# A change to a kernel

A Trainium2 kernel in raw Bass. Each change is traced through the code before it is run; then its result is given, and at the end why.

## The inputs

From the reference program:

~~~python
kernel_name = 'mk_adj_resnorm_d2_adj_r2_b9aadf'
_drawn_inputs = setup_inputs
def setup_inputs(seed: int=0):
    np.random.seed(seed)
    _w = jnp.asarray
    def _rec_inputs():
        import jax
        import jax.numpy as jnp
        _gk = jax.random.key(seed)
        x = 7.22e-05 + 1 * jax.random.normal(jax.random.fold_in(_gk, 1), (16, 512, 256), jnp.float32)
        _a = jax.random.bernoulli(jax.random.fold_in(_gk, 2), 0.00390625, (16, 512, 512))
        _a = jnp.logical_or(_a, jnp.swapaxes(_a, -1, -2))
        _a = jnp.logical_or(_a, jnp.eye(512, dtype=bool))
        _af = _a.astype(jnp.float32)
        _af = _af * jax.random.uniform(jax.random.fold_in(_gk, 3), (16, 512, 512), jnp.float32, 0.05, 1)
        adj = _af
        return (x, adj)
    x, adj = _rec_inputs()
    def _L0_gnn_setup():
        import jax, jax.numpy as jnp
        import numpy as np
        key = jax.random.key(seed)
        k1, k2, k3 = jax.random.split(key, 3)
        B, N, F, D = (8, 1024, 256, 256)
        x = jax.random.normal(k1, (B, N, F), dtype=jnp.float32)
        a = jax.random.uniform(k2, (B, N, N), dtype=jnp.float32)
        kernel = jax.random.normal(k3, (F, D), dtype=jnp.float32) * (1.0 / np.sqrt(F))
        return {'x': x, 'a': a, 'kernel': kernel}
    _L0_gnn_all = _L0_gnn_setup()
    _L0_gnn_in = {k: v for k, v in _L0_gnn_all.items() if k in ('kernel',)}
    del _L0_gnn_all
    def _L1_gnn_setup():
        import jax, jax.numpy as jnp
        import numpy as np
        B, N, D = (8, 1024, 256)
        key = jax.random.key(seed)
        ks = jax.random.split(key, 8)
        scale = 0.5 / np.sqrt(D)
        x = jax.random.normal(ks[0], (B, N, D), dtype=jnp.float32)
        adj = jax.random.uniform(ks[1], (B, N, N), dtype=jnp.float32)
        Wq_w = jax.random.normal(ks[2], (D, D), dtype=jnp.float32) * scale
        Wk_w = jax.random.normal(ks[3], (D, D), dtype=jnp.float32) * scale
        Wv_w = jax.random.normal(ks[4], (D, D), dtype=jnp.float32) * scale
        Wq_b = jnp.zeros((D,), dtype=jnp.float32)
        Wk_b = jnp.zeros((D,), dtype=jnp.float32)
        Wv_b = jnp.zeros((D,), dtype=jnp.float32)
        return {'x': x, 'adj': adj, 'Wq_w': Wq_w, 'Wq_b': Wq_b, 'Wk_w': Wk_w, 'Wk_b': Wk_b, 'Wv_w': Wv_w, 'Wv_b': Wv_b}
    _L1_gnn_all = _L1_gnn_setup()
    _L1_gnn_in = {k: v for k, v in _L1_gnn_all.items() if k in ('Wq_w', 'Wq_b', 'Wk_w', 'Wk_b', 'Wv_w', 'Wv_b')}
    del _L1_gnn_all
    return {'x': x, 'adj': adj, 'L0_gnn_kernel': _L0_gnn_in['kernel'], 'L1_gnn_Wq_w': _L1_gnn_in['Wq_w'], 'L1_gnn_Wq_b': _L1_gnn_in['Wq_b'], 'L1_gnn_Wk_w': _L1_gnn_in['Wk_w'], 'L1_gnn_Wk_b': _L1_gnn_in['Wk_b'], 'L1_gnn_Wv_w': _L1_gnn_in['Wv_w'], 'L1_gnn_Wv_b': _L1_gnn_in['Wv_b']}
def setup_inputs(seed=0):
    import zlib
    import numpy as np
    out = dict(_drawn_inputs(seed))
    spreads = {'L1_gnn_Wq_b': (0.0, 0.1), 'L1_gnn_Wk_b': (0.0, 0.1), 'L1_gnn_Wv_b': (0.0, 0.1)}
    factors = {}
    for name, (base, spread) in spreads.items():
        noise = np.random.default_rng([zlib.crc32(name.encode()), seed]).standard_normal(out[name].shape)
        drawn = base * np.exp(spread * noise) if base else spread * noise
        out[name] = jnp.asarray(drawn.astype(out[name].dtype))
    for name, factor in factors.items():
        out[name] = (out[name] * factor).astype(out[name].dtype)
    return out
~~~

## The kernel

This version passes the check below. Parts that the changes do not touch are left out, as marked.

~~~python
import concourse.bass as bass
from concourse import mybir
from contextlib import ExitStack
P = 128
GRAPHS = 16
NODES = 512
FEATURES = 256
BLOCKS = NODES // P
CHUNKS = FEATURES // P
HALF = NODES // 2
VCOLS = FEATURES + 2
BANK = 512
EPS = 1e-5
def build(nc, x, adj_t, w0, wq_bq, wk, wv_t, bq_rep, bk_col, bv_rep, identity, out):
    f32, f32r = mybir.dt.float32, mybir.dt.float32r
    ALU, ACT, AX = mybir.AluOpType, mybir.ActivationFunctionType, mybir.AxisListType
    with ExitStack() as ctx:
        def sbuf(name, shape, dtype=f32):
            return ctx.enter_context(nc.sbuf_tensor(name, shape, dtype))
        def sem(name):
            return ctx.enter_context(nc.semaphore(name))
        adj = sbuf("adj", [P, 2, BLOCKS, NODES])
        xin = sbuf("xin", [P, 2, BLOCKS, FEATURES])
        adj_h = sbuf("adj_h", [P, BLOCKS, NODES], f32r)
        adj_l = sbuf("adj_l", [P, BLOCKS, NODES], f32r)
        x_h = sbuf("x_h", [P, BLOCKS, FEATURES], f32r)
        x_l = sbuf("x_l", [P, BLOCKS, FEATURES], f32r)
        t_h = sbuf("t_h", [P, 2, CHUNKS, HALF], f32r)
        t_l = sbuf("t_l", [P, 2, CHUNKS, HALF], f32r)
        r = sbuf("r", [P, BLOCKS, FEATURES])
# ... lines 31 to 36 left out
        v_h = sbuf("v_h", [P, BLOCKS, VCOLS], f32r)
        v_l = sbuf("v_l", [P, BLOCKS, VCOLS], f32r)
# ... lines 39 to 41 left out
        wgt_h = sbuf("wgt_h", [P, BLOCKS, NODES], f32r)
        wgt_l = sbuf("wgt_l", [P, BLOCKS, NODES], f32r)
        u = sbuf("u", [P, BLOCKS, FEATURES])
        yout = sbuf("yout", [P, 2, BLOCKS, FEATURES])
# ... lines 46 to 58 left out
        rstd2 = sbuf("rstd2", [P, BLOCKS])
        shift2 = sbuf("shift2", [P, BLOCKS])
# ... lines 61 to 76 left out
        psum = ctx.enter_context(nc.psum_tensor("psum", [P, 8, BANK], f32))
        Y_BANK = [0, 1]
        V_BANK = 2
        S_BANK = [6, 7, 0, 1]
        T_BANK = [2, 3]
        O_BANK = [4, 5]
        X1T_BANK = [4, 5]
        Q_BANK = [6, 7, 3, 2]
        FOLD_BANK = [0, 1]
        BIAS_BANK = 6
        x_in = [sem("x_in0"), sem("x_in1")]
        adj_in = [sem("adj_in0"), sem("adj_in1")]
        adj0_in = [sem(f"adj0_in{k}") for k in range(BLOCKS)]
        stored = [sem("stored0"), sem("stored1")]
        last_stored = [sem("last_stored0"), sem("last_stored1")]
        w0_in, wk_in, wq_in, wv_in, bv_in, id_in = (
# ... lines 93 to 95 left out
        fold_mm, bias_mm, bias_out = sem("fold_mm"), sem("bias_mm"), sem("bias_out")
        wqkh_out, wqkl_out = sem("wqkh_out"), sem("wqkl_out")
        wvc_out, wvh_out, wvl_out = sem("wvc_out"), sem("wvh_out"), sem("wvl_out")
        xh_out, xl_out = sem("xh_out"), sem("xl_out")
        adjh_out, adjl_out = sem("adjh_out"), sem("adjl_out")
        t_mm, th_out, tl_out = sem("t_mm"), sem("th_out"), sem("tl_out")
        o_mm, r_out = sem("o_mm"), sem("r_out")
# ... lines 103 to 105 left out
        shift1_out, x1_out, x1_out_act = sem("shift1_out"), sem("x1_out"), sem("x1_out_act")
        x1b_out = sem("x1b_out")
        x1t_mm, x1th_out, x1tl_out = sem("x1t_mm"), sem("x1th_out"), sem("x1tl_out")
        y_mm, yh_out, yl_out = sem("y_mm"), sem("yh_out"), sem("yl_out")
        v_mm, vh_out, vl_out = sem("v_mm"), sem("vh_out"), sem("vl_out")
        c_out = sem("c_out")
        s_mm, exp_out = sem("s_mm"), sem("exp_out")
        wgt_out, wgth_out, wgtl_out = sem("wgt_out"), sem("wgth_out"), sem("wgtl_out")
        q_mm, rsum_out, u_out = sem("q_mm"), sem("rsum_out"), sem("u_out")
        mv2_out, var2_out, rstd2_out, shift2_out = sem("mv2_out"), sem("var2_out"), sem("rstd2_out"), sem("shift2_out")
        norm_out = sem("norm_out")
        def reach(engine, semaphore, i, m, each, nth):
            value = m * each + nth
            if isinstance(i, int):
                if i * each + value > 0:
                    engine.wait_ge(semaphore, i * each + value)
            else:
                engine.wait_ge(semaphore, i * each + value)
        def reach_dma(engine, by_parity, i, m, earlier=0):
            value = 16 * (m // 2 + 1 - earlier)
            if isinstance(i, int):
                if 8 * i + value > 0:
                    engine.wait_ge(by_parity[m % 2], 8 * i + value)
            else:
                engine.wait_ge(by_parity[m % 2], i * 8 + value)
        def exists(i, m):
            return not isinstance(i, int) or 0 <= i + m < GRAPHS
        def is_first(i, m):
            return isinstance(i, int) and i + m == 0
        def is_last(i, m):
            return isinstance(i, int) and i + m == GRAPHS - 1
        def each_turn(engine, turn):
            for b in range(-1, 2):
                turn(0, b)
            with engine.Fori(1, GRAPHS // 2 - 1) as pair:
                for m in range(2):
                    turn(pair * 2, m)
            for b in range(GRAPHS - 2, GRAPHS + 1):
                turn(0, b)
        def graph(dram, i, m):
            return dram[bass.ds(i + m, 1), :, :].rearrange("g p n -> (g p) n")
        def passes(high, low, moving_high, moving_low):
            return ((high, moving_high), (high, moving_low), (low, moving_high))
        def low_last(high, low, moving_high, moving_low):
            return ([(high, mv, c) for c in range(CHUNKS) for mv in (moving_high, moving_low)]
                    + [(low, moving_high, c) for c in range(CHUNKS)])
        block = ctx.enter_context(nc.Block())
        @block.sync
        def _(sp):
            def load_x(i, m):
                sp.dma_start(xin[:, m % 2].rearrange("p k f -> p (k f)"), graph(x, i, m)).then_inc(x_in[m % 2], 16)
            def store_pair(pair):
                cols = slice(2 * pair * FEATURES, 2 * (pair + 1) * FEATURES)
                sp.dma_start(out[GRAPHS - 1, :, cols],
                             yout[:, (GRAPHS - 1) % 2, 2 * pair:2 * pair + 2, :].rearrange("p k f -> p (k f)")
                             ).then_inc(last_stored[pair], 16)
            def load_adj(i, m):
                sp.dma_start(adj[:, m % 2].rearrange("p k n -> p (k n)"), graph(adj_t, i, m)).then_inc(adj_in[m % 2], 16)
            load_x(0, 0)
            for k in range(BLOCKS):
                sp.dma_start(adj[:, 0, k, :], adj_t[0, :, k * NODES:(k + 1) * NODES]).then_inc(adj0_in[k], 16)
            for tile, dram, loaded in ((w0_f, w0, w0_in), (wk_f, wk, wk_in), (wq_f, wq_bq, wq_in), (wv_f, wv_t, wv_in)):
                sp.dma_start(tile[:, :, :].rearrange("p k f -> p (k f)"), dram).then_inc(loaded, 16)
            sp.dma_start(ident[:, :], identity).then_inc(id_in, 16)
            sp.dma_start(bkc[:, :], bk_col).then_inc(bk_in, 16)
            sp.dma_start(bqr[:, :, :].rearrange("p k f -> p (k f)"), bq_rep).then_inc(bqr_in, 16)
            sp.dma_start(bv[:, :], bv_rep).then_inc(bv_in, 16)
            load_x(0, 1)
            load_adj(0, 1)
            def turn(i, m):
                if exists(i, m) and exists(i, m + 2):
                    reach(sp, r_out, i, m, 2, 2)
                    load_x(i, m + 2)
                if exists(i, m - 1):
                    if is_last(i, m - 1):
                        sp.wait_ge(norm_out, 2 * GRAPHS)
                        store_pair(1)
                    else:
                        reach(sp, norm_out, i, m - 1, 2, 2)
                        sp.dma_start(graph(out, i, m - 1), yout[:, (m - 1) % 2].rearrange("p k f -> p (k f)")
                                     ).then_inc(stored[(m - 1) % 2], 16)
                if exists(i, m) and exists(i, m + 2):
                    reach(sp, wgt_out, i, m, 4, 4)
                    load_adj(i, m + 2)
                if is_last(i, m):
                    sp.wait_ge(norm_out, 2 * GRAPHS - 1)
                    store_pair(0)
            each_turn(sp, turn)
            sp.wait_ge(stored[0], 16 * GRAPHS // 2)
            sp.wait_ge(stored[1], 16 * (GRAPHS // 2 - 1))
            for pair in range(2):
                sp.wait_ge(last_stored[pair], 16)
        @block.tensor
        def _(pe):
            def fold_weights():
                pe.wait_ge(wk_in, 16)
                pe.wait_ge(wq_in, 16)
                for c in range(CHUNKS):
                    for o in range(CHUNKS):
                        last = nc.tensor.matmul(psum[:, FOLD_BANK[c], 0:VCOLS], wk_f[:, o, c * P:(c + 1) * P],
                                                wq_f[:, o, :], start=(o == 0), stop=(o == CHUNKS - 1))
                last.then_inc(fold_mm, 1)
            def fold_biases():
                pe.wait_ge(bk_in, 16)
                pe.wait_ge(bqr_in, 16)
                for c in range(CHUNKS):
                    for o in range(CHUNKS):
                        nc.tensor.matmul(psum[:, BIAS_BANK, c:c + 1], wq_f[:, o, c * P:(c + 1) * P], bkc[:, o:o + 1],
                                         start=(o == 0), stop=(o == CHUNKS - 1))
                for o in range(CHUNKS):
                    last = nc.tensor.matmul(psum[:, BIAS_BANK, CHUNKS:CHUNKS + 1], bqr[:, o, :], bkc[:, o:o + 1],
                                            start=(o == 0), stop=(o == CHUNKS - 1))
                last.then_inc(bias_mm, 1)
# ... lines 219 to 230 left out
            def make_v(i, m):
                reach(pe, u_out, i, m - 1, 4, 4)
                for k in range(BLOCKS):
                    rows = slice(k * P, (k + 1) * P)
                    for n, (st, mv, c) in enumerate(low_last(x1t_h, x1t_l, wv_h, wv_l)):
                        last = nc.tensor.matmul(psum[:, V_BANK + k, 0:VCOLS], st[:, c, rows], mv[:, c, :],
                                                start=(n == 0), stop=(n == 3 * CHUNKS - 1))
                    if k % 2:
                        last.then_inc(v_mm, 1)
            def make_scores(i, m):
                reach(pe, yh_out, i, m, 2, 2)
                reach(pe, yl_out, i, m, 2, 2)
                for k in range(BLOCKS):
                    rows = slice(k * P, (k + 1) * P)
                    for n, (st, mv, c) in enumerate(low_last(y_h, y_l, x1t_h, x1t_l)):
                        last = nc.tensor.matmul(psum[:, S_BANK[k], :], st[:, c, rows], mv[:, c, :],
                                                start=(n == 0), stop=(n == 3 * CHUNKS - 1))
                    last.then_inc(s_mm, 1)
            def make_t(i, m):
                reach(pe, xh_out, i, m, 1, 1)
                reach(pe, xl_out, i, m, 1, 1)
                reach(pe, vl_out, i, m - 1, 2, 2)
                for half in range(2):
                    nodes = slice(half * HALF, (half + 1) * HALF)
                    for f in range(CHUNKS):
                        cols = slice(f * P, (f + 1) * P)
                        for k in range(BLOCKS):
                            if half == 0 and f == 0:
                                reach(pe, adjh_out, i, m, 4, k + 1)
                                reach(pe, adjl_out, i, m, 4, k + 1)
                            for n, (st, mv) in enumerate(passes(x_h, x_l, adj_h, adj_l)):
                                last = nc.tensor.matmul(psum[:, T_BANK[half], f * HALF:(f + 1) * HALF],
                                                        st[:, k, cols], mv[:, k, nodes],
                                                        start=(k == 0 and n == 0), stop=(k == BLOCKS - 1 and n == 2))
                    last.then_inc(t_mm, 1)
            def make_o(i, m):
                for half in range(2):
                    reach(pe, th_out, i, m, 2, half + 1)
                    for k in range(2):
                        rows = slice(k * P, (k + 1) * P)
                        for n, (st, mv, c) in enumerate(low_last(t_h, t_l, w0_h, w0_l)):
                            if k == 0 and n == 2 * CHUNKS:
                                reach(pe, tl_out, i, m, 2, half + 1)
                            last = nc.tensor.matmul(psum[:, O_BANK[half], k * FEATURES:(k + 1) * FEATURES],
                                                    st[:, half, c, rows], mv[:, c, :],
                                                    start=(n == 0), stop=(n == 3 * CHUNKS - 1))
                    last.then_inc(o_mm, 1)
            def make_attention(i, m, q):
                if q == 0:
                    reach(pe, vh_out, i, m, 2, 2)
                    reach(pe, vl_out, i, m, 2, 2)
                rows = slice(q * P, (q + 1) * P)
                for k in range(BLOCKS):
                    if q == 0:
                        reach(pe, wgth_out, i, m, 4, k + 1)
                        reach(pe, wgtl_out, i, m, 4, k + 1)
                    for n, (st, mv) in enumerate(passes(wgt_h, wgt_l, v_h, v_l)):
                        last = nc.tensor.matmul(psum[:, Q_BANK[q], 0:VCOLS], st[:, k, rows], mv[:, k, :],
                                                start=(k == 0 and n == 0), stop=(k == BLOCKS - 1 and n == 2))
                last.then_inc(q_mm, 1)
            def make_x1t(i, m):
                for k in range(BLOCKS):
                    if k % 2 == 0:
                        reach(pe, x1_out, i, m, 2, k // 2 + 1)
                    else:
                        reach(pe, x1_out_act, i, m, 2, k // 2 + 1)
                    for c in range(CHUNKS):
                        last = nc.tensor.transpose(psum[:, X1T_BANK[c], k * P:(k + 1) * P],
                                                   x1[:, k, c * P:(c + 1) * P], ident[:, :])
                last.then_inc(x1t_mm, 1)
            def turn(i, m):
                if exists(i, m):
                    if is_first(i, m):
                        pe.wait_ge(wqkh_out, 1)
                        pe.wait_ge(wqkl_out, 1)
                    make_y(i, m)
                    if is_first(i, m):
                        pe.wait_ge(wvh_out, 1)
                        pe.wait_ge(wvl_out, 1)
                    make_v(i, m)
                    make_scores(i, m)
                if exists(i, m + 1):
                    make_t(i, m + 1)
                    if is_first(i, m + 1):
                        pe.wait_ge(w0h_out, 1)
                        pe.wait_ge(w0l_out, 1)
                    make_o(i, m + 1)
                    if is_first(i, m + 1):
                        fold_weights()
                if exists(i, m):
                    for q in range(3):
                        make_attention(i, m, q)
                if exists(i, m + 1):
                    if is_first(i, m + 1):
                        pe.wait_ge(id_in, 16)
                    make_x1t(i, m + 1)
                    if is_first(i, m + 1):
                        fold_biases()
                if exists(i, m):
                    make_attention(i, m, 3)
            each_turn(pe, turn)
        @block.scalar
        def _(act):
            flat = lambda t: t[:, :, :].rearrange("p a b -> p (a b)")
            nc.scalar.preload_act_table(ACT.Exp)
            def split_x(i, m):
                reach_dma(act, x_in, i, m)
                nc.scalar.activation(flat(x_h), xin[:, m % 2].rearrange("p k f -> p (k f)"), ACT.Copy).then_inc(xh_out, 1)
            def split_adj(i, m, k):
                if is_first(i, m):
                    act.wait_ge(adj0_in[k], 16)
                elif k == 0:
                    reach_dma(act, adj_in, i, m, earlier=(m + 1) % 2)
                nc.scalar.activation(adj_h[:, k, :], adj[:, m % 2, k, :], ACT.Copy).then_inc(adjh_out, 1)
            split_x(0, 0)
            def normalise(i, m, pair):
                reach(act, shift2_out, i, m, 2, pair + 1)
                if pair == 0:
                    reach_dma(act, stored, i, m - 2)
                for k in (2 * pair, 2 * pair + 1):
                    last = nc.scalar.activation(yout[:, m % 2, k, :], u[:, k, :], ACT.Identity,
                                                bias=shift2[:, k:k + 1], scale=rstd2[:, k:k + 1])
                last.then_inc(norm_out, 1)
            def turn(i, m):
                now, after = exists(i, m), exists(i, m + 1)
                if after:
                    split_adj(i, m + 1, 0)
                    split_adj(i, m + 1, 1)
                for fo in range(CHUNKS):
                    if now:
                        if is_first(i, m) and fo == 0:
                            act.wait_ge(bias_out, 1)
                        reach(act, y_mm, i, m, 2, fo + 1)
                        nc.scalar.activation(y_h[:, fo, :], psum[:, Y_BANK[fo], :], ACT.Identity,
                                             bias=y_bias[:, fo:fo + 1]).then_inc(yh_out, 1)
                    if after:
                        split_adj(i, m + 1, 2 + fo)
                if is_first(i, m + 1):
                    act.wait_ge(w0_in, 16)
                    nc.scalar.activation(flat(w0_h), flat(w0_f), ACT.Copy).then_inc(w0h_out, 1)
                if now:
                    for pair in range(2):
                        reach(act, v_mm, i, m, 2, pair + 1)
                        nc.scalar.activation(v_h[:, 2 * pair:2 * pair + 2, 0:FEATURES],
                                             psum[:, V_BANK + 2 * pair:V_BANK + 2 * pair + 2, 0:FEATURES],
                                             ACT.Copy).then_inc(vh_out, 1)
                if exists(i, m - 1) and not is_last(i, m):
                    if not is_last(i, m - 1):
                        normalise(i, m - 1, 0)
                    normalise(i, m - 1, 1)
                def split_weights(k):
                    reach(act, wgt_out, i, m, 4, k + 1)
                    nc.scalar.activation(wgt_h[:, k, :], wgt[:, k, :], ACT.Copy).then_inc(wgth_out, 1)
# ... lines 384 to 392 left out
                if after:
                    for half in range(2):
                        reach(act, t_mm, i, m + 1, 2, half + 1)
                        nc.scalar.activation(t_h[:, half].rearrange("p c n -> p (c n)"), psum[:, T_BANK[half], :],
                                             ACT.Copy).then_inc(th_out, 1)
                if exists(i, m + 2) and exists(i, m + 1):
                    split_x(i, m + 2)
                if after:
                    for half in range(2):
                        k = 2 * half + 1
                        reach(act, shift1_out, i, m + 1, 2, half + 1)
                        nc.scalar.activation(x1[:, k, :], r[:, k, :], ACT.Identity, bias=shift1[:, k:k + 1],
                                             scale=mrstd1[:, k:k + 1]).then_inc(x1_out_act, 1)
                if is_first(i, m + 1):
                    act.wait_ge(fold_mm, 1)
                    nc.scalar.activation(wqk_h[:, :, :], psum[:, 0:2, 0:FEATURES], ACT.Copy).then_inc(wqkh_out, 1)
                    act.wait_ge(wvc_out, 1)
                    nc.scalar.activation(flat(wv_h), flat(wv_f), ACT.Copy).then_inc(wvh_out, 1)
                if after:
                    reach(act, x1t_mm, i, m + 1, 1, 1)
# ... lines 413 to 420 left out
        def _(dve):
# ... lines 422 to 425 left out
            nc.vector.memset(as32(v_h[:, :, FEATURES + 1:VCOLS]), 0.0)
            nc.vector.memset(as32(v_l[:, :, FEATURES:VCOLS]), 0.0)
            def find_mask(i, m):
                reach_dma(dve, x_in, i, m)
                nc.vector.tensor_reduce(xmax[:, :], xin[:, m % 2], AX.X, ALU.max,
                                        apply_absolute_value=True).then_inc(mask_max, 1)
                reach(dve, mask_max, i, m, 1, 1)
                nc.vector.tensor_scalar(mask[:, :], xmax[:, :], 0.0, None, ALU.is_gt).then_inc(mask_out, 1)
            def add_attention(i, m, queries):
                for q in queries:
                    reach(dve, q_mm, i, m, 4, q + 1)
                    nc.vector.reciprocal(rsum[:, q:q + 1], psum[:, Q_BANK[q], FEATURES:FEATURES + 1]).then_inc(rsum_out, 1)
                if queries[0] == 0:
                    reach(dve, x1b_out, i, m, 1, 1)
                for q in queries:
                    reach(dve, rsum_out, i, m, 4, q + 1)
                    nc.vector.scalar_tensor_tensor(u[:, q, :], psum[:, Q_BANK[q], 0:FEATURES], rsum[:, q:q + 1],
                                                   x1b[:, q, :], ALU.mult, ALU.add).then_inc(u_out, 1)
            def sum_statistics(i, m, queries):
                for q in queries:
                    reach(dve, u_out, i, m, 4, q + 1)
                    nc.vector.bn_stats(stats2[:, q, :], u[:, q, :])
            def find_variances(i, m, pairs):
                dve.drain()
                for pair in pairs:
                    for q in (2 * pair, 2 * pair + 1):
                        last = nc.vector.bn_aggr(mv2[:, q, :], stats2[:, q, :])
                    last.then_inc(mv2_out, 1)
                for pair in pairs:
                    blocks = slice(2 * pair, 2 * pair + 2)
                    reach(dve, mv2_out, i, m, 2, pair + 1)
                    nc.vector.tensor_scalar(var2[:, blocks], mv2[:, blocks, 1], EPS, None, ALU.add).then_inc(var2_out, 1)
            def find_shift(i, m, pair):
                blocks = slice(2 * pair, 2 * pair + 2)
                reach(dve, rstd2_out, i, m, 2, pair + 1)
                nc.vector.scalar_tensor_tensor(shift2[:, blocks], mv2[:, blocks, 0], -1.0, rstd2[:, blocks],
                                               ALU.mult, ALU.mult).then_inc(shift2_out, 1)
            def turn(i, m):
                now, after = exists(i, m), exists(i, m + 1)
                if exists(i, m - 1):
                    if is_last(i, m - 1):
                        for q in (2, 3):
                            add_attention(i, m - 1, (q,))
                            sum_statistics(i, m - 1, (q,))
                        find_variances(i, m - 1, (1,))
                        find_shift(i, m - 1, 1)
                    else:
                        add_attention(i, m - 1, (2, 3))
                        sum_statistics(i, m - 1, (0, 1))
                if is_first(i, m + 1):
                    for k in range(BLOCKS):
                        dve.wait_ge(adjh_out, k + 1)
                        nc.vector.tensor_tensor(adj_l[:, k, :], adj[:, 0, k, :], as32(adj_h[:, k, :]),
                                                ALU.subtract).then_inc(adjl_out, 1)
                for fo in range(CHUNKS):
                    if now:
# ... lines 482 to 503 left out
                def split_weights(k):
                    reach(dve, wgth_out, i, m, 4, k + 1)
                    nc.vector.tensor_tensor(wgt_l[:, k, :], wgt[:, k, :], as32(wgt_h[:, k, :]),
                                            ALU.subtract).then_inc(wgtl_out, 1)
                if now:
                    for k in range(BLOCKS):
                        reach(dve, exp_out, i, m, 4, k + 1)
                        nc.vector.tensor_tensor(wgt[:, k, :], expo[:, k, :], adj[:, m % 2, k, :],
                                                ALU.mult).then_inc(wgt_out, 1)
                        if k:
                            split_weights(k - 1)
                    split_weights(BLOCKS - 1)
                if after:
                    for half in range(2):
                        reach(dve, th_out, i, m + 1, 2, half + 1)
                        nc.vector.tensor_tensor(t_l[:, half].rearrange("p c n -> p (c n)"), psum[:, T_BANK[half], :],
                                                as32(t_h[:, half].rearrange("p c n -> p (c n)")),
                                                ALU.subtract).then_inc(tl_out, 1)
                    for half in range(2):
                        blocks = slice(2 * half, 2 * half + 2)
                        reach(dve, o_mm, i, m + 1, 2, half + 1)
                        nc.vector.scalar_tensor_tensor(r[:, blocks, :].rearrange("p k f -> p (k f)"),
                                                       psum[:, O_BANK[half], :], 0.0,
                                                       xin[:, (m + 1) % 2, blocks, :].rearrange("p k f -> p (k f)"),
                                                       ALU.max, ALU.add).then_inc(r_out, 1)
                        reach(dve, r_out, i, m + 1, 2, half + 1)
                        for k in (2 * half, 2 * half + 1):
# ... lines 531 to 554 left out
                if is_first(i, m + 1):
                    dve.wait_ge(wqkh_out, 1)
                    nc.vector.tensor_tensor(wqk_l[:, :, :], psum[:, 0:2, 0:FEATURES], as32(wqk_h[:, :, :]),
                                            ALU.subtract).then_inc(wqkl_out, 1)
                    dve.wait_ge(wv_in, 16)
                    nc.vector.tensor_copy(wv_f[:, :, FEATURES], psum[:, 0:2, FEATURES]).then_inc(wvc_out, 1)
                if after:
                    for c in range(CHUNKS):
                        reach(dve, x1th_out, i, m + 1, 2, c + 1)
                        nc.vector.tensor_tensor(x1t_l[:, c, :], psum[:, X1T_BANK[c], :], as32(x1t_h[:, c, :]),
                                                ALU.subtract).then_inc(x1tl_out, 1)
                if is_last(i, m):
                    sum_statistics(i, m, (0, 1))
                    find_variances(i, m, (0,))
                    find_shift(i, m, 0)
                if is_first(i, m + 1):
                    dve.wait_ge(bias_mm, 1)
                    nc.vector.tensor_copy(bqbk[:, :], psum[:, BIAS_BANK, CHUNKS:CHUNKS + 1])
                    nc.vector.tensor_copy(y_bias[:, :], psum[:, BIAS_BANK, 0:CHUNKS]).then_inc(bias_out, 1)
            each_turn(dve, turn)
        @block.gpsimd
        def _(pool):
            flat = lambda t: t[:, :, :].rearrange("p a b -> p (a b)")
            as32 = lambda ap: ap.bitcast(f32)
            def split_x(i, m):
                reach(pool, xh_out, i, m, 1, 1)
                nc.gpsimd.tensor_tensor(flat(x_l), xin[:, m % 2].rearrange("p k f -> p (k f)"), as32(flat(x_h)),
                                        ALU.subtract).then_inc(xl_out, 1)
            def find_deviation(i, m, pair):
                blocks = slice(2 * pair, 2 * pair + 2)
                reach(pool, var2_out, i, m, 2, pair + 1)
                nc.gpsimd.tensor_tensor(rstd2[:, blocks], var2[:, blocks], neg_half[:, blocks],
                                        ALU.pow).then_inc(rstd2_out, 1)
            split_x(0, 0)
            pool.wait_ge(w0h_out, 1)
            nc.gpsimd.tensor_tensor(flat(w0_l), flat(w0_f), as32(flat(w0_h)), ALU.subtract).then_inc(w0l_out, 1)
            pool.wait_ge(const_set, 1)
            def turn(i, m):
                if exists(i, m - 1):
                    if not is_last(i, m - 1):
                        find_deviation(i, m - 1, 0)
                    find_deviation(i, m - 1, 1)
                if exists(i, m + 1) and not is_first(i, m + 1):
                    for k in range(BLOCKS):
                        reach(pool, adjh_out, i, m + 1, 4, k + 1)
                        nc.gpsimd.tensor_tensor(adj_l[:, k, :], adj[:, (m + 1) % 2, k, :], as32(adj_h[:, k, :]),
                                                ALU.subtract).then_inc(adjl_out, 1)
                if exists(i, m):
                    if is_first(i, m):
                        pool.wait_ge(bv_in, 16)
                    reach(pool, x1_out, i, m, 2, 2)
                    reach(pool, x1_out_act, i, m, 2, 2)
                    nc.gpsimd.tensor_tensor(x1b[:, :, :], x1[:, :, :],
                                            bv[:, :].unsqueeze(1).to_broadcast([P, BLOCKS, FEATURES]),
                                            ALU.add).then_inc(x1b_out, 1)
                if exists(i, m + 1):
                    for half in range(2):
                        blocks = slice(2 * half, 2 * half + 2)
                        reach(pool, var1_out, i, m + 1, 2, half + 1)
                        nc.gpsimd.tensor_tensor(rstd1[:, blocks], var1[:, blocks], neg_half[:, blocks],
                                                ALU.pow).then_inc(rstd1_out, 1)
                if is_first(i, m + 1):
                    pool.wait_ge(wvh_out, 1)
                    nc.gpsimd.tensor_tensor(flat(wv_l), flat(wv_f), as32(flat(wv_h)), ALU.subtract).then_inc(wvl_out, 1)
                if exists(i, m + 2) and exists(i, m + 1):
                    split_x(i, m + 2)
                if is_last(i, m):
                    find_deviation(i, m, 0)
            each_turn(pool, turn)
def kernel(x, adj, L0_gnn_kernel, L1_gnn_Wq_w, L1_gnn_Wq_b, L1_gnn_Wk_w, L1_gnn_Wk_b, L1_gnn_Wv_w, L1_gnn_Wv_b):
# ... lines 625 to 628 left out
    def by_partition(a):
        a = np.asarray(a)
        *lead, rows, n = a.shape
        a = a.reshape(*lead, rows // P, P, n)
        return np.ascontiguousarray(np.moveaxis(a, -3, -2).reshape(*lead, P, rows // P * n))
# ... lines 634 to 650 left out
    args = [nc.dram_tensor(f"in_{n}", a.shape, mb.dt.from_np(a.dtype), kind="ExternalInput").ap() for n, a in ins.items()]
    out = nc.dram_tensor("out", (GRAPHS, P, BLOCKS * FEATURES), mb.dt.float32, kind="ExternalOutput").ap()
# ... lines 653 to 657 left out
~~~

## The check

Each version is built for the chip and then run in the instruction-level simulator with its race detector on. The run must end, and the outputs must be finite and agree with the reference within bounds. A version can fail by a data race, a semaphore race, a deadlock, NaN or inf, wrong values, a read of memory that it has not written, or a refusal by the build. The simulator fills memory that was never written with NaN and refuses most reads of bytes that still belong to an earlier tile.

## Change 1, to the kernel above

~~~diff
--- before.py
+++ after.py
@@ -23,8 +23,8 @@
         xin = sbuf("xin", [P, 2, BLOCKS, FEATURES])
         adj_h = sbuf("adj_h", [P, BLOCKS, NODES], f32r)
         adj_l = sbuf("adj_l", [P, BLOCKS, NODES], f32r)
-        x_h = sbuf("x_h", [P, BLOCKS, FEATURES], f32r)
-        x_l = sbuf("x_l", [P, BLOCKS, FEATURES], f32r)
+        x_h = sbuf("x_h", [P, 2, BLOCKS, FEATURES], f32r)
+        x_l = sbuf("x_l", [P, 2, BLOCKS, FEATURES], f32r)
         t_h = sbuf("t_h", [P, 2, CHUNKS, HALF], f32r)
         t_l = sbuf("t_l", [P, 2, CHUNKS, HALF], f32r)
         r = sbuf("r", [P, BLOCKS, FEATURES])
@@ -79,6 +79,7 @@
         V_BANK = 2
         S_BANK = [6, 7, 0, 1]
         T_BANK = [2, 3]
+        T0_BANK = [[2, 3], [6, 7]]
         O_BANK = [4, 5]
         X1T_BANK = [4, 5]
         Q_BANK = [6, 7, 3, 2]
@@ -86,6 +87,7 @@
         BIAS_BANK = 6
         x_in = [sem("x_in0"), sem("x_in1")]
         adj_in = [sem("adj_in0"), sem("adj_in1")]
+        x0_in = [sem(f"x0_in{k}") for k in range(BLOCKS)]
         adj0_in = [sem(f"adj0_in{k}") for k in range(BLOCKS)]
         stored = [sem("stored0"), sem("stored1")]
         last_stored = [sem("last_stored0"), sem("last_stored1")]
@@ -96,6 +98,7 @@
         fold_mm, bias_mm, bias_out = sem("fold_mm"), sem("bias_mm"), sem("bias_out")
         wqkh_out, wqkl_out = sem("wqkh_out"), sem("wqkl_out")
         wvc_out, wvh_out, wvl_out = sem("wvc_out"), sem("wvh_out"), sem("wvl_out")
+        x0h_out, x0l_out = sem("x0h_out"), sem("x0l_out")
         xh_out, xl_out = sem("xh_out"), sem("xl_out")
         adjh_out, adjl_out = sem("adjh_out"), sem("adjl_out")
         t_mm, th_out, tl_out = sem("t_mm"), sem("th_out"), sem("tl_out")
@@ -113,7 +116,7 @@
         wgt_out, wgth_out, wgtl_out = sem("wgt_out"), sem("wgth_out"), sem("wgtl_out")
         q_mm, rsum_out, u_out = sem("q_mm"), sem("rsum_out"), sem("u_out")
         mv2_out, var2_out, rstd2_out, shift2_out = sem("mv2_out"), sem("var2_out"), sem("rstd2_out"), sem("shift2_out")
-        norm_out = sem("norm_out")
+        norm_out, norm_out_dve = sem("norm_out"), sem("norm_out_dve")
         def reach(engine, semaphore, i, m, each, nth):
             value = m * each + nth
             if isinstance(i, int):
@@ -144,6 +147,10 @@
                 turn(0, b)
         def graph(dram, i, m):
             return dram[bass.ds(i + m, 1), :, :].rearrange("g p n -> (g p) n")
+        def t_in_psum(i, m, half):
+            if is_first(i, m):
+                return psum[:, T0_BANK[half][0]:T0_BANK[half][0] + CHUNKS, 0:HALF]
+            return psum[:, T_BANK[half], :].rearrange("p (c n) -> p c n", c=CHUNKS)
         def passes(high, low, moving_high, moving_low):
             return ((high, moving_high), (high, moving_low), (low, moving_high))
         def low_last(high, low, moving_high, moving_low):
@@ -161,8 +168,8 @@
                              ).then_inc(last_stored[pair], 16)
             def load_adj(i, m):
                 sp.dma_start(adj[:, m % 2].rearrange("p k n -> p (k n)"), graph(adj_t, i, m)).then_inc(adj_in[m % 2], 16)
-            load_x(0, 0)
             for k in range(BLOCKS):
+                sp.dma_start(xin[:, 0, k, :], x[0, :, k * FEATURES:(k + 1) * FEATURES]).then_inc(x0_in[k], 16)
                 sp.dma_start(adj[:, 0, k, :], adj_t[0, :, k * NODES:(k + 1) * NODES]).then_inc(adj0_in[k], 16)
             for tile, dram, loaded in ((w0_f, w0, w0_in), (wk_f, wk, wk_in), (wq_f, wq_bq, wq_in), (wv_f, wv_t, wv_in)):
                 sp.dma_start(tile[:, :, :].rearrange("p k f -> p (k f)"), dram).then_inc(loaded, 16)
@@ -179,6 +186,7 @@
                 if exists(i, m - 1):
                     if is_last(i, m - 1):
                         sp.wait_ge(norm_out, 2 * GRAPHS)
+                        sp.wait_ge(norm_out_dve, 1)
                         store_pair(1)
                     else:
                         reach(sp, norm_out, i, m - 1, 2, 2)
@@ -246,23 +254,37 @@
                         last = nc.tensor.matmul(psum[:, S_BANK[k], :], st[:, c, rows], mv[:, c, :],
                                                 start=(n == 0), stop=(n == 3 * CHUNKS - 1))
                     last.then_inc(s_mm, 1)
+            def add_to_t(bank, parity, half, f, k):
+                nodes = slice(half * HALF, (half + 1) * HALF)
+                cols = slice(f * P, (f + 1) * P)
+                for n, (st, mv) in enumerate(passes(x_h, x_l, adj_h, adj_l)):
+                    last = nc.tensor.matmul(bank, st[:, parity, k, cols], mv[:, k, nodes],
+                                            start=(k == 0 and n == 0), stop=(k == BLOCKS - 1 and n == 2))
+                return last
             def make_t(i, m):
-                reach(pe, xh_out, i, m, 1, 1)
-                reach(pe, xl_out, i, m, 1, 1)
-                reach(pe, vl_out, i, m - 1, 2, 2)
-                for half in range(2):
-                    nodes = slice(half * HALF, (half + 1) * HALF)
-                    for f in range(CHUNKS):
-                        cols = slice(f * P, (f + 1) * P)
-                        for k in range(BLOCKS):
-                            if half == 0 and f == 0:
-                                reach(pe, adjh_out, i, m, 4, k + 1)
-                                reach(pe, adjl_out, i, m, 4, k + 1)
-                            for n, (st, mv) in enumerate(passes(x_h, x_l, adj_h, adj_l)):
-                                last = nc.tensor.matmul(psum[:, T_BANK[half], f * HALF:(f + 1) * HALF],
-                                                        st[:, k, cols], mv[:, k, nodes],
-                                                        start=(k == 0 and n == 0), stop=(k == BLOCKS - 1 and n == 2))
-                    last.then_inc(t_mm, 1)
+                if is_first(i, m):
+                    for k in range(BLOCKS):
+                        pe.wait_ge(x0h_out, k + 1)
+                        pe.wait_ge(x0l_out, k + 1)
+                        pe.wait_ge(adjh_out, k + 1)
+                        pe.wait_ge(adjl_out, k + 1)
+                        for half in range(2):
+                            for f in range(CHUNKS):
+                                last = add_to_t(psum[:, T0_BANK[half][f], 0:HALF], 0, half, f, k)
+                            if k == BLOCKS - 1:
+                                last.then_inc(t_mm, 1)
+                else:
+                    reach(pe, xh_out, i, m, 1, 0)
+                    reach(pe, xl_out, i, m, 1, 0)
+                    reach(pe, vl_out, i, m - 1, 2, 2)
+                    for half in range(2):
+                        for f in range(CHUNKS):
+                            for k in range(BLOCKS):
+                                if half == 0 and f == 0:
+                                    reach(pe, adjh_out, i, m, 4, k + 1)
+                                    reach(pe, adjl_out, i, m, 4, k + 1)
+                                last = add_to_t(psum[:, T_BANK[half], f * HALF:(f + 1) * HALF], m % 2, half, f, k)
+                        last.then_inc(t_mm, 1)
             def make_o(i, m):
                 for half in range(2):
                     reach(pe, th_out, i, m, 2, half + 1)
@@ -275,29 +297,30 @@
                                                     st[:, half, c, rows], mv[:, c, :],
                                                     start=(n == 0), stop=(n == 3 * CHUNKS - 1))
                     last.then_inc(o_mm, 1)
-            def make_attention(i, m, q):
-                if q == 0:
+            def make_attention(i, m, queries, keys=range(BLOCKS)):
+                if queries[0] == 0:
                     reach(pe, vh_out, i, m, 2, 2)
                     reach(pe, vl_out, i, m, 2, 2)
-                rows = slice(q * P, (q + 1) * P)
-                for k in range(BLOCKS):
-                    if q == 0:
+                for k in keys:
+                    if queries[0] == 0:
                         reach(pe, wgth_out, i, m, 4, k + 1)
                         reach(pe, wgtl_out, i, m, 4, k + 1)
-                    for n, (st, mv) in enumerate(passes(wgt_h, wgt_l, v_h, v_l)):
-                        last = nc.tensor.matmul(psum[:, Q_BANK[q], 0:VCOLS], st[:, k, rows], mv[:, k, :],
-                                                start=(k == 0 and n == 0), stop=(k == BLOCKS - 1 and n == 2))
-                last.then_inc(q_mm, 1)
-            def make_x1t(i, m):
-                for k in range(BLOCKS):
-                    if k % 2 == 0:
-                        reach(pe, x1_out, i, m, 2, k // 2 + 1)
-                    else:
-                        reach(pe, x1_out_act, i, m, 2, k // 2 + 1)
+                    for q in queries:
+                        for n, (st, mv) in enumerate(passes(wgt_h, wgt_l, v_h, v_l)):
+                            last = nc.tensor.matmul(psum[:, Q_BANK[q], 0:VCOLS], st[:, k, q * P:(q + 1) * P], mv[:, k, :],
+                                                    start=(k == 0 and n == 0), stop=(k == BLOCKS - 1 and n == 2))
+                        if k == BLOCKS - 1:
+                            last.then_inc(q_mm, 1)
+            def make_x1t(i, m, half):
+                reach(pe, x1_out, i, m, 2, half + 1)
+                for k in (2 * half, 2 * half + 1):
+                    if k % 2:
+                        reach(pe, x1_out_act, i, m, 2, half + 1)
                     for c in range(CHUNKS):
                         last = nc.tensor.transpose(psum[:, X1T_BANK[c], k * P:(k + 1) * P],
                                                    x1[:, k, c * P:(c + 1) * P], ident[:, :])
-                last.then_inc(x1t_mm, 1)
+                if half == 1:
+                    last.then_inc(x1t_mm, 1)
             def turn(i, m):
                 if exists(i, m):
                     if is_first(i, m):
@@ -317,43 +340,51 @@
                     make_o(i, m + 1)
                     if is_first(i, m + 1):
                         fold_weights()
-                if exists(i, m):
+                if is_last(i, m):
+                    make_attention(i, m, (0, 1, 2))
+                    make_attention(i, m, (3,))
+                elif exists(i, m):
                     for q in range(3):
-                        make_attention(i, m, q)
+                        make_attention(i, m, (q,))
                 if exists(i, m + 1):
                     if is_first(i, m + 1):
                         pe.wait_ge(id_in, 16)
-                    make_x1t(i, m + 1)
+                    make_x1t(i, m + 1, 0)
+                    if exists(i, m):
+                        make_attention(i, m, (3,), (0,))
+                    make_x1t(i, m + 1, 1)
+                    if exists(i, m):
+                        make_attention(i, m, (3,), range(1, BLOCKS))
                     if is_first(i, m + 1):
                         fold_biases()
-                if exists(i, m):
-                    make_attention(i, m, 3)
             each_turn(pe, turn)
         @block.scalar
         def _(act):
             flat = lambda t: t[:, :, :].rearrange("p a b -> p (a b)")
             nc.scalar.preload_act_table(ACT.Exp)
             def split_x(i, m):
-                reach_dma(act, x_in, i, m)
-                nc.scalar.activation(flat(x_h), xin[:, m % 2].rearrange("p k f -> p (k f)"), ACT.Copy).then_inc(xh_out, 1)
+                reach_dma(act, x_in, i, m, earlier=(m + 1) % 2)
+                nc.scalar.activation(x_h[:, m % 2], xin[:, m % 2], ACT.Copy).then_inc(xh_out, 1)
             def split_adj(i, m, k):
-                if is_first(i, m):
-                    act.wait_ge(adj0_in[k], 16)
-                elif k == 0:
+                if k == 0:
                     reach_dma(act, adj_in, i, m, earlier=(m + 1) % 2)
                 nc.scalar.activation(adj_h[:, k, :], adj[:, m % 2, k, :], ACT.Copy).then_inc(adjh_out, 1)
-            split_x(0, 0)
+            for k in range(BLOCKS):
+                act.wait_ge(x0_in[k], 16)
+                nc.scalar.activation(x_h[:, 0, k], xin[:, 0, k], ACT.Copy).then_inc(x0h_out, 1)
+                act.wait_ge(adj0_in[k], 16)
+                nc.scalar.activation(adj_h[:, k, :], adj[:, 0, k, :], ACT.Copy).then_inc(adjh_out, 1)
             def normalise(i, m, pair):
                 reach(act, shift2_out, i, m, 2, pair + 1)
                 if pair == 0:
                     reach_dma(act, stored, i, m - 2)
-                for k in (2 * pair, 2 * pair + 1):
+                for k in ((3,) if is_last(i, m) and pair == 1 else (2 * pair, 2 * pair + 1)):
                     last = nc.scalar.activation(yout[:, m % 2, k, :], u[:, k, :], ACT.Identity,
                                                 bias=shift2[:, k:k + 1], scale=rstd2[:, k:k + 1])
                 last.then_inc(norm_out, 1)
             def turn(i, m):
                 now, after = exists(i, m), exists(i, m + 1)
-                if after:
+                if after and not is_first(i, m + 1):
                     split_adj(i, m + 1, 0)
                     split_adj(i, m + 1, 1)
                 for fo in range(CHUNKS):
@@ -363,7 +394,7 @@
                         reach(act, y_mm, i, m, 2, fo + 1)
                         nc.scalar.activation(y_h[:, fo, :], psum[:, Y_BANK[fo], :], ACT.Identity,
                                              bias=y_bias[:, fo:fo + 1]).then_inc(yh_out, 1)
-                    if after:
+                    if after and not is_first(i, m + 1):
                         split_adj(i, m + 1, 2 + fo)
                 if is_first(i, m + 1):
                     act.wait_ge(w0_in, 16)
@@ -393,10 +424,9 @@
                 if after:
                     for half in range(2):
                         reach(act, t_mm, i, m + 1, 2, half + 1)
-                        nc.scalar.activation(t_h[:, half].rearrange("p c n -> p (c n)"), psum[:, T_BANK[half], :],
-                                             ACT.Copy).then_inc(th_out, 1)
-                if exists(i, m + 2) and exists(i, m + 1):
-                    split_x(i, m + 2)
+                        nc.scalar.activation(t_h[:, half], t_in_psum(i, m + 1, half), ACT.Copy).then_inc(th_out, 1)
+                        if half == 0 and exists(i, m + 2):
+                            split_x(i, m + 2)
                 if after:
                     for half in range(2):
                         k = 2 * half + 1
@@ -426,7 +456,11 @@
             nc.vector.memset(as32(v_h[:, :, FEATURES + 1:VCOLS]), 0.0)
             nc.vector.memset(as32(v_l[:, :, FEATURES:VCOLS]), 0.0)
             def find_mask(i, m):
-                reach_dma(dve, x_in, i, m)
+                if is_first(i, m):
+                    for k in range(BLOCKS):
+                        dve.wait_ge(x0_in[k], 16)
+                else:
+                    reach_dma(dve, x_in, i, m, earlier=(m + 1) % 2)
                 nc.vector.tensor_reduce(xmax[:, :], xin[:, m % 2], AX.X, ALU.max,
                                         apply_absolute_value=True).then_inc(mask_max, 1)
                 reach(dve, mask_max, i, m, 1, 1)
@@ -467,8 +501,13 @@
                         for q in (2, 3):
                             add_attention(i, m - 1, (q,))
                             sum_statistics(i, m - 1, (q,))
+                            if q == 2:
+                                find_shift(i, m - 1, 0)
                         find_variances(i, m - 1, (1,))
                         find_shift(i, m - 1, 1)
+                        dve.wait_ge(shift2_out, 2 * GRAPHS)
+                        nc.vector.tensor_scalar(yout[:, (m - 1) % 2, 2, :], u[:, 2, :], rstd2[:, 2:3], shift2[:, 2:3],
+                                                ALU.mult, ALU.add).then_inc(norm_out_dve, 1)
                     else:
                         add_attention(i, m - 1, (2, 3))
                         sum_statistics(i, m - 1, (0, 1))
@@ -516,8 +555,7 @@
                 if after:
                     for half in range(2):
                         reach(dve, th_out, i, m + 1, 2, half + 1)
-                        nc.vector.tensor_tensor(t_l[:, half].rearrange("p c n -> p (c n)"), psum[:, T_BANK[half], :],
-                                                as32(t_h[:, half].rearrange("p c n -> p (c n)")),
+                        nc.vector.tensor_tensor(t_l[:, half], t_in_psum(i, m + 1, half), as32(t_h[:, half]),
                                                 ALU.subtract).then_inc(tl_out, 1)
                     for half in range(2):
                         blocks = slice(2 * half, 2 * half + 2)
@@ -566,7 +604,6 @@
                 if is_last(i, m):
                     sum_statistics(i, m, (0, 1))
                     find_variances(i, m, (0,))
-                    find_shift(i, m, 0)
                 if is_first(i, m + 1):
                     dve.wait_ge(bias_mm, 1)
                     nc.vector.tensor_copy(bqbk[:, :], psum[:, BIAS_BANK, CHUNKS:CHUNKS + 1])
@@ -577,15 +614,17 @@
             flat = lambda t: t[:, :, :].rearrange("p a b -> p (a b)")
             as32 = lambda ap: ap.bitcast(f32)
             def split_x(i, m):
-                reach(pool, xh_out, i, m, 1, 1)
-                nc.gpsimd.tensor_tensor(flat(x_l), xin[:, m % 2].rearrange("p k f -> p (k f)"), as32(flat(x_h)),
+                reach(pool, xh_out, i, m, 1, 0)
+                nc.gpsimd.tensor_tensor(x_l[:, m % 2], xin[:, m % 2], as32(x_h[:, m % 2]),
                                         ALU.subtract).then_inc(xl_out, 1)
             def find_deviation(i, m, pair):
                 blocks = slice(2 * pair, 2 * pair + 2)
                 reach(pool, var2_out, i, m, 2, pair + 1)
                 nc.gpsimd.tensor_tensor(rstd2[:, blocks], var2[:, blocks], neg_half[:, blocks],
                                         ALU.pow).then_inc(rstd2_out, 1)
-            split_x(0, 0)
+            for k in range(BLOCKS):
+                pool.wait_ge(x0h_out, k + 1)
+                nc.gpsimd.tensor_tensor(x_l[:, 0, k], xin[:, 0, k], as32(x_h[:, 0, k]), ALU.subtract).then_inc(x0l_out, 1)
             pool.wait_ge(w0h_out, 1)
             nc.gpsimd.tensor_tensor(flat(w0_l), flat(w0_f), as32(flat(w0_h)), ALU.subtract).then_inc(w0l_out, 1)
             pool.wait_ge(const_set, 1)
@@ -607,6 +646,8 @@
                     nc.gpsimd.tensor_tensor(x1b[:, :, :], x1[:, :, :],
                                             bv[:, :].unsqueeze(1).to_broadcast([P, BLOCKS, FEATURES]),
                                             ALU.add).then_inc(x1b_out, 1)
+                if exists(i, m + 2) and exists(i, m + 1):
+                    split_x(i, m + 2)
                 if exists(i, m + 1):
                     for half in range(2):
                         blocks = slice(2 * half, 2 * half + 2)
@@ -616,8 +657,6 @@
                 if is_first(i, m + 1):
                     pool.wait_ge(wvh_out, 1)
                     nc.gpsimd.tensor_tensor(flat(wv_l), flat(wv_f), as32(flat(wv_h)), ALU.subtract).then_inc(wvl_out, 1)
-                if exists(i, m + 2) and exists(i, m + 1):
-                    split_x(i, m + 2)
                 if is_last(i, m):
                     find_deviation(i, m, 0)
             each_turn(pool, turn)
~~~

### Trace

1. The hunks in order:
- `x_h`, `x_l` gain a parity axis.
- `T0_BANK` and `t_in_psum` give graph 0's T the banks 2, 3, 6, 7.
- `x0_in`, `x0h_out`, `x0l_out`, `norm_out_dve` are new semaphores.
- SP loads graph 0's x by block; `store_pair(1)` also waits on `norm_out_dve`.
- PE: `make_t` splits into a first-graph form and a general form; `make_attention` takes queries and keys; `make_x1t` takes a half; attention 3 is interleaved with the transposes.
- ACT: prologue splits by block; `split_x` moves between the two T halves; the last `normalise` covers only block 3.
- DVE: `find_mask` waits change; `find_shift(15, 0)` moves to turn 16; a new `tensor_scalar` writes `yout`.
- Pool: prologue by block; `split_x` moves up.

2. Space: `x_h` and `x_l` grow 4 KiB each per partition, and the printed tiles are far from the usable size. Seven semaphores are added. The omitted tiles prevent an exact sum, but the growth is small.

3. Do the new x counts agree? `x_in[0]` no longer counts graph 0. For graph 2, `earlier=(m + 1) % 2` is 1 and the wait is 16*(1+1-1)=16, after one load. With i=2, m=2 (graph 4) it is 16+16=32, after loads 2 and 4. Graph 1 waits 16; graph 15 (i=12, m=3) waits 96+32=128, eight odd loads. `xh_out` and `xl_out` now start at graph 1, and nth=0 asks for g. The counts are consistent.

4. Can `x_h[:, m % 2]` be overwritten early? In turn 0, `split_x(0, 2)` follows the wait for `t_mm` 3, while graph 0's last read ended with `t_mm` 2. TensorE matmuls complete in program order, as the Trainium skill's TensorE page states. Pool's `x_l` write waits `xh_out` 2, issued after that point. Pool's earlier read of `x_h` precedes PE's `xl_out`/`x0l_out` wait. This is closed in every middle trip alike.

5. Does moving `split_x` make a cycle? ACT waits for x(m+2), which SP loads at the head of turn m after `r_out` of graph m, produced in turn m-1. Pool waits `xh_out`, which needs `t_mm` half 0 of m+1 and that load. Neither needs Pool's later `rstd1`. For turn -1, graph 1 is loaded unconditionally. No cycle results.

6. First T: four groups stay open across k, in banks 2, 3, 6, 7, one per bank, so each `start` clears only its own bank. Half 0's increment comes after f=1, and ACT then reads banks 2 and 3 while PE writes 6 and 7. `make_o` waits for both `th_out` and `tl_out` before `fold_biases` touches bank 6. `t_in_psum` has shape [P, 2, 256], matching `t_h[:, half]`.

7. Prologue first writers: ACT waits `x0_in[k]` then `adj0_in[k]`; Pool waits `x0h_out`; PE waits the four semaphores at k+1. `split_adj` skips graph 0 in turn -1, so `adjh_out` still reaches 4. `find_mask` waits all four `x0_in`. These reads are written first.

8. Interleaved attention 3: key 0 opens bank 2 and transposes write banks 4 and 5 in between, so the group's bits survive. The old transposes waited at k=0, 1, 2, 3 on `x1_out` 1, `x1_out_act` 1, `x1_out` 2, `x1_out_act` 2; the new order is the same. `q_mm` is raised once, at key 3. Bank 2's T readers finished before `make_o` ended.

9. Last graph's attention (0, 1, 2): at key 0, query 1 writes bank 7, which is `S_BANK[1]`, having waited, as for the weights, only for `wgth_out` and `wgtl_out` of block 0. Could ACT still be reading bank 7 for exp of block 1? DVE does `wgt[0]`, then waits `exp_out` k=1, makes `wgt[1]`, and only then `if k: split_weights(k - 1)` raises the first `wgtl_out`. PE's `reach(pe, wgtl_out, i, m, 4, k + 1)` therefore implies that exp 1 is finished. Bank 3 is covered by `vl_out` 2. The exp calls are partly left out; the printed DVE count of four decides it.

10. `find_shift(15, 0)` in turn 16: it waits `rstd2_out` 31, supplied by Pool's turn 15 `find_deviation(i, m, 0)`. It raises `shift2_out` to 31, then pair 1 to 32. `q_mm` 63 depends only on PE, whose ACT inputs precede. The placement of ACT's last pair-0 normalise is left out, but `normalise` begins with `reach(act, shift2_out, ...)`, so it cannot pass before 31. DVE does not wait on it, hence no cycle.

11. New DVE `tensor_scalar`: operands are SBUF, with per-partition fp32 scalars. `u[:, 2, :]` is ordered by the `u_out` wait, `rstd2` by the `rstd2_out` wait in `find_shift`, `shift2` by `wait_ge(shift2_out, 2 * GRAPHS)`. ACT's pair 1 now writes only block 3, so the two writers are disjoint. `store_pair(1)` waits both `norm_out` 32 and `norm_out_dve` 1. The reads and the later store are closed.

12. What about the earlier user of the destination? It is `yout[:, 1, 2, :]`. Graph 13 has parity 1, and SP's turn 14 starts a DMA that reads all of `yout[:, 1]` and raises `stored[1]` to 7*16=112. Who waits for it? The printed code has `if pair == 0: reach_dma(act, stored, i, m - 2)`, an ACT wait: 16*(13//2+1)=112. It stands in normalise(15, 0), after `shift2_out` 31.

13. Does that wait reach DVE by another path? After raising 31, DVE waits on `q_mm` 64, `rsum_out`, `u_out`, `mv2_out`, `rstd2_out` 32 and its own `shift2_out` 32. `q_mm` comes from PE's last attention, whose waits concern v and the weights. `rstd2_out` comes from Pool after `var2_out`, a DVE signal. None follows ACT's `stored` wait or `norm_out` 31. That part of DVE's turn 16 is fully printed. Earlier DVE work cannot have seen ACT's pass either, because ACT needs 31 first.

14. Does a later DMA give the order? Graph 15's x and adj loads are issued in turn 13, before store 13 in turn 14. DVE waits for no DMA issued after it, and the Trainium skill's DMA page gives the completion semaphore as the ordering between dependent accesses. The old ACT block 2 write sat behind the wait; the moved one does not. The DVE write and the store-13 read are unordered. In time the store probably ends long before, so the values could be right, but a detector that follows semaphores has no edge.

15. Weighing: the counts, T banks, parity buffers and last attention close. The single fault found is the unordered overwrite of `yout[:, 1, 2, :]` against graph 13's output DMA, absent of an order on every schedule. The forecast is a data race reported at the last graph; the residual doubt is an earlier `stored[1]` wait in lines left out, or a detector that only looks at overlap in time.

Verdict before the run: it fails with a data race (chance of passing: 14 in 100).

### Result

The version failed with a data race.

~~~text
RaceCondition: Single-core race (core 0)
WRITE(yout) without proper synchronization with prior op READ(yout) that updates stored1 to 112, but this WRITE only waited on stored1 >= 96. The prior op is SDMA packets on HWDGE queue of SP (qSPDynamicHW) engines 0,1,2,3,4,5,6,7,8,9,10,11,12,13,14,15 (#59 on engine 0).
Prior Instruction I-144 :  SP DMACopy wait:S[norm_out]>=28 out=[dt.float32@out_set+1703936:[[1024, 128], [1, 1024]]] in=[dt.float32@yout_set+1024:[[2048, 128], [1, 1024]]] queue=qSPDynamicHW mode=Copy oob_is_err=True cce_op=AluOpType.bypass single_packet=False ant_dge_precooked=True  update:S[stored1]+=16
Current Instruction I-2681 : DVE TensorScalarPtr wait:S[shift2_out]>=32 out=[dt.float32@yout_set+1536:[[2048, 128], [1, 256]]] in=[dt.float32@u_set+512:[[1024, 128], [1, 256]], dt.float32@rstd2_set+2:[[4, 128], [1, 1]], dt.float32@shift2_set+2:[[4, 128], [1, 1]]] op0=AluOpType.mult reverse0=False op1=AluOpType.add reverse1=False apply_transpose=False is_tensor_scalar_addr=False is_scalar_tensor_tensor=False is_tensor_tensor_scan=False negate_second_output=False  update:S[norm_out_dve]++1
~~~

## Trying a fix

Steps 12 to 14 found this fault. The prior read is graph 13's output DMA (`norm_out` >= 28), raising `stored1` to 112; DVE's write of `yout[:, 1, 2, :]` inherits only 96, graph 13's own ACT wait for graph 11's store. DVE needs 112 itself.

~~~diff
--- before.py
+++ after.py
@@ -507,4 +507,5 @@
                         find_shift(i, m - 1, 1)
                         dve.wait_ge(shift2_out, 2 * GRAPHS)
+                        dve.wait_ge(stored[1], 16 * (GRAPHS // 2 - 1))
                         nc.vector.tensor_scalar(yout[:, (m - 1) % 2, 2, :], u[:, 2, :], rstd2[:, 2:3], shift2[:, 2:3],
                                                 ALU.mult, ALU.add).then_inc(norm_out_dve, 1)
~~~

Graphs 1, 3, up to 13 raise `stored[1]` seven times, so 112 is its final value and means that graph 13's store has finished reading. Graph 15 uses `last_stored`, so no later increment can race with the wait. SP issues that store in turn 14 after `norm_out` 28, which needs nothing from DVE's turn 16, so no cycle arises. No memory is added. The remaining risk is a second fault hidden behind the first, partly in left-out lines. Chance of passing: 88 in 100.

The patched version passed the check.

The run confirms the cause: with DVE's own wait for `stored[1]` at 112, the check passed (the patched version was not run on a chip). The patch cures the fault with just the missing edge and keeps all of the change. It gives up only the overlap of DVE's write with graph 13's store. A DVE wait for `norm_out` 31 would also order it, but would add ACT's pair 0 work.

## Why change 1 failed

A wait for the full completion count of a store orders it before a later write of the bytes it reads, as the Trainium skill's DMA page says of dependent accesses. Before the change, the wait `reach_dma(act, stored, i, m - 2)` in `normalise` stood ahead of this write on ACT's own queue.

On a chip nothing holds the write back either. The store was issued two turns earlier and would probably have finished, so harm is possible but unproved (not run).

The trace in hindsight. The trace's forecast was right. Steps 12 and 13 decided it, and they hold: the only printed wait for `stored[1]` at 112 that stands before a write of `yout` is ACT's (SP's closing wait for 112 comes after every turn), and DVE's path after `shift2_out` 31 never meets it. Step 9 rested partly on left-out exp lines, and the place of the last pair-0 `normalise` in step 10 is left out. The result settles step 15's doubt: no hidden wait reaches 112. The patched version passed, so the check found no second fault behind the first.

To carry over. When a write to a DMA-drained buffer moves to another engine, check that the new engine itself waits, directly or through a later signal, for the completion count of the last store that read those bytes.
